# A change to a kernel

A Trainium2 kernel in raw Bass. Each change is traced through the code before it is run; then its result is given, and at the end why.

## The inputs

The reference program's inputs, by name, type and shape:

~~~text
x: float32 [2048, 256]
adj: float32 [2048, 2048]
L0_gnn_weight: float32 [256, 256]
L2_gnn_Wq: float32 [256, 256]
L2_gnn_bq: float32 [256]
L2_gnn_Wk: float32 [256, 256]
L2_gnn_bk: float32 [256]
L2_gnn_Wv: float32 [256, 256]
L2_gnn_bv: float32 [256]
L3_gnn_Wks: float32 [8, 256, 64]
L3_gnn_Wqs: float32 [8, 256, 64]
L3_gnn_Wvs: float32 [8, 256, 64]
L3_gnn_Wo: float32 [8, 64, 256]
~~~

## The kernel

This version passes the check below. Parts that the changes do not touch are left out, as marked.

~~~python
import concourse.bass as bass
from concourse import mybir
from contextlib import ExitStack
F32 = mybir.dt.float32
F32R = mybir.dt.float32r
I32 = mybir.dt.int32
ALU = mybir.AluOpType
ACT = mybir.ActivationFunctionType
AX = mybir.AxisListType
P = 128
N = 2048
D = 256
TILES = N // P
DC = D // P
BLK = 512
CHUNKS = N // BLK
SUB = BLK // P
HELD = 4
HEADS = 8
KD = 64
HK = HEADS * KD
LN_EPS = 1e-5
EDGE_EPS = 1e-12
ATT_SCALE = float(D) ** -0.5
HEAD_SCALE = float(KD) ** -0.5
IDENTITY_BIAS = 0.01
MASK_VAL = 1e16
LOWEST = -3.0e38
Z_LAG = 3
FLAG_STEPS = 10
NORMS_BOUND = (1e8 / (D * HEAD_SCALE)) ** 2
def active(t, lag, count=TILES):
    return not isinstance(t, int) or lag <= t < count + lag
def wait(eng, sem, value):
    if not isinstance(value, int) or value > 0:
        eng.wait_ge(sem, value)
def own_instruction(eng, held):
    eng.sem_inc(held, 1)
def over_tiles(eng, step, lag=0, count=TILES, peel=2, slots=2, tail=0):
    for t in range(peel):
        step(t, t % slots)
    with eng.Fori(peel // slots, (count - tail) // slots) as group:
        for s in range(slots):
            step(group * slots + s, s)
    for t in range(count - tail, count + lag):
        step(t, t % slots)
def loaded(t, s, slots=2):
    return (t - s) * (16 // slots) + 16
def tile_cols(t):
    return bass.ds(t * P, P)
def f32(ap):
    return ap.bitcast(F32)
def build(nc, x, xT, adj, adjT, adj_diag, w0, wqT, bq, wkT, bk, wvT, bv, hwk, hwq, hwv, hwvT, hwo, hwo_rows,
          ident_in, out):
    with ExitStack() as ctx:
        def sb(name, shape, dt=F32):
            return ctx.enter_context(nc.sbuf_tensor(name, shape, dt))
        def sem(name):
            return ctx.enter_context(nc.semaphore(name))
        X = sb("X", [P, TILES, D])
        XT = sb("XT", [P, DC, N])
        opA_hi = sb("opA_hi", [P, TILES, D], F32R)
        opA_lo = sb("opA_lo", [P, TILES, D], F32R)
        with nc.sbuf_tensor("opB_hi", [P, TILES, D], F32R) as opB_hi, \
                nc.sbuf_tensor("opB_lo", [P, TILES, D], F32R) as opB_lo, \
                nc.sbuf_tensor("edges", [P, CHUNKS, BLK], F32R) as edges:
            pass
        X2 = sb("X2", [P, TILES, D])
        incidences = sb("incidences", [P, 2, N])
        heads = sb("heads", [P, N])
        keyT_hi = sb("keyT_hi", [P, DC, N], F32R)
        keyT_lo = sb("keyT_lo", [P, DC, N], F32R)
        raw = sb("raw", [P, 2, N])
        part_hi = sb("part_hi", [P, CHUNKS, BLK], F32R)
        part_lo = sb("part_lo", [P, CHUNKS, BLK], F32R)
        w0_sb = sb("w0_sb", [P, DC, D])
        wqT_sb = sb("wqT_sb", [P, DC, D])
        wkT_sb = sb("wkT_sb", [P, DC, D])
        wvT_sb = sb("wvT_sb", [P, DC, D])
        bq_sb = sb("bq_sb", [P, DC])
        bk_sb = sb("bk_sb", [P, DC])
        bv_sb = sb("bv_sb", [P, D])
        stage = sb("stage", [P, 2, HK * D // P])
        wvo_sb = sb("wvo_sb", [P, DC, D])
        ident = sb("ident", [P, P])
        ident_r = sb("ident_r", [P, P], F32R)
        ones = sb("ones", [P, P])
        ones_r = sb("ones_r", [P, 1], F32R)
# ... lines 89 to 115 left out
        xT_tile = sb("xT_tile", [P, 2, DC, P])
# ... lines 117 to 131 left out
        psum = ctx.enter_context(nc.psum_tensor("psum", [P, 8, BLK], F32))
# ... lines 133 to 142 left out
        held_columns = bank[0][:, 0:2]
        edges_flat = edges[:, :, :].rearrange("p q n -> p (q n)")
        xw_out = [bank[(v + 2) % 4][:, 0:D] for v in range(4)]
        wvo_out = [bank[3][:, c * D:(c + 1) * D] for c in range(DC)]
        totals = bank[2][0:1, 0:4]
        acc_weighted = [wide[:, s, 0:D] for s in range(2)]
        rc_out = [wide[:, 2 + s, 0:P] for s in range(2)]
        inc = [incidences[:, k, :] for k in range(2)]
        HALF = N // 2
        xT_out1 = bank[0][:, 0:D].rearrange("p (c q) -> p c q", c=DC)
        key_out = bank[1][:, 0:D].rearrange("p (c q) -> p c q", c=DC)
        value_out = bank[2][:, 0:D]
        q_out = bank[3][:, 0:D].rearrange("p (c q) -> p c q", c=DC)
        xT_out2 = bank[3][:, D:2 * D].rearrange("p (c q) -> p c q", c=DC)
        attended = bank[2][:, 0:D]
        mixed = bank[2][:, D:2 * D]
        mixed_last = wide[:, 0, 0:D]
        def mixed_of(u):
            return mixed_last if isinstance(u, int) and u >= TILES - 3 else mixed
        ident_in_sem, x_in = sem("ident_in"), [sem(f"x_in{k}") for k in range(2)]
        xT_in, w_in, stage_vo_in, stage_qk_in = (sem(n) for n in ("xT_in", "w_in", "stage_vo_in", "stage_qk_in"))
        row_in = [sem(f"row_in{s}") for s in range(4)]
        row_summed, row_counted = sem("row_summed"), sem("row_counted")
        held_lo_done, held_summed, held_row, held_column, held_taken = (
            sem(n) for n in ("held_lo", "held_summed", "held_row", "held_column", "held_taken"))
        dve_held, pe_held = sem("dve_held"), sem("pe_held")
        consts, ones_ready, ident_ready = sem("consts"), sem("ones_ready"), sem("ident_ready")
        xw_done, wvo_ps, wvo_ready = sem("xw_done"), sem("wvo_ps"), sem("wvo_ready")
        norms_done, degree_step, flag_step = sem("norms_done"), sem("degree_step"), sem("flag_step")
        deg1_done, dinv_done, rcount_done = sem("deg1_done"), sem("dinv_done"), sem("rcount_done")
        z_hi, z_lo, totals_done = sem("z_hi"), sem("z_lo"), sem("totals_done")
        def named(prefix, names):
            return {n: sem(f"{prefix}_{n}") for n in names.split()}
        L0 = named("l0", "in0 in1 hi lo chunk_used acc branch y stats mv veps rstd xn")
        L1 = named("l1", "in0 in1 rc_diag rc_ps heads inc acc y stats mv veps rstd xn rows "
                         "signs xT_ps xT xT_all key_ps key_hi key_lo value_ps value value_hi value_lo")
        L2 = named("l2", "in0 in1 q_ps qf q_hi q_lo scores masked mx nmax exp tr_ps w_hi w_lo attended "
                         "rsum y stats mv veps rstd xn rows xT_ps xT xT_all mixed "
                         "y3 stats3 mv3 veps3 rstd3 out stored0 stored1")
        G = named("l3", "weights key_ps key_hi key_lo value_ps value_hi value_lo adj_in q_ps qf q_hi q_lo "
                        "scores penalty taken masked mx exp tr_ps w_hi w_lo attended rsum head head_t_ps head_t mixed "
                        "added stats mv veps rstd normed stored0 stored1 zeroed")
        head_wq, head_wk, head_wv = (stage[:, 0, k * DC * KD:(k + 1) * DC * KD].rearrange("p (c k) -> p c k", c=DC)
                                     for k in range(3))
        head_wo = stage[0:KD, 1, 0:D]
        head_key_hi, head_key_lo = keyT_hi[0:KD, 0, :], keyT_lo[0:KD, 0, :]
        head_value_hi, head_value_lo = opA_hi[:, :, 0:KD], opA_lo[:, :, 0:KD]
        head_qf, head_q_hi, head_q_lo = qf[0:KD, 0, :], q_hi[0:KD, 0, :], q_lo[0:KD, 0, :]
        head_key_out = wide[0:KD, :, :]
        head_value_out = [bank[2 + k][:, :].rearrange("p (t k) -> p t k", t=TILES // 2) for k in range(2)]
        head_q_out = bank[3][0:KD, 0:P]
        head_attended = bank[2][:, 0:KD]
        head_padded = vf[:, 0:P]
        head_T_out, head_T = bank[3][:, 0:P], qf[:, 1, :]
        head_mixed = bank[2][:, 0:D]
        scores_sb, adj_sb = raw[:, 0, :], raw[:, 1, :]
        def needed(eng):
            eng.wait_ge(flag_step, FLAG_STEPS)
            return eng.value_load(flag_int[0:1, 0:1], min_val=0, max_val=2 * N * N + 1) >= 1
        def heads_and_tiles(eng, per_head, per_tile):
            with eng.Fori(0, HEADS) as h:
                per_head(h)
                with eng.Fori(0, TILES) as t:
                    per_tile(h * TILES + t, t)
        def operand_tiles(t, s):
            if not isinstance(t, int) or t > HELD + 2:
                return [(t - Z_LAG, (s - Z_LAG) % 4)]
            return [(v, v) for v in {HELD: (0,), HELD + 1: (1,), HELD + 2: (2, 3)}.get(t, ())]
        def next_split(t, s):
            if not isinstance(t, int) or HELD + 2 <= t < TILES:
                return [(t - HELD, s, q) for q in range(CHUNKS)]
            return [(0, 0, q) for q in range(CHUNKS)] if t == 0 else [None] * CHUNKS
        def late_split(t):
            return [(1, 1, q) for q in range(CHUNKS) if t == q + 1] if isinstance(t, int) else []
        def score_order(u):
            return (0, 2, 1, 3) if isinstance(u, int) and u == 0 else range(CHUNKS)
# ... lines 219 to 222 left out
        def _(sp):
            def rows(t, s):
                wait(sp, row_summed, t - 3)
                wait(sp, row_counted, t - 3)
                held = isinstance(t, int) and t < HELD
                sp.dma_start(row_slot[s], (adjT if held else adj)[tile_cols(t), :]).then_inc(row_in[s], 16)
            over_tiles(sp, rows, peel=4, slots=4)
            def blocks0(n, s):
                if isinstance(n, int) and n < 2:
                    sp.wait_ge(row_summed, TILES - 3 + n)
                    sp.wait_ge(row_counted, TILES - 3 + n)
                wait(sp, L0["lo"], (n - 1) * CHUNKS)
                sp.dma_start(raw[:, s, :], adjT[tile_cols(n + HELD), :]).then_inc(L0[f"in{s}"], 16)
                if isinstance(n, int) and n < 2:
                    sp.wait_ge(row_summed, TILES - 1 + n)
                    sp.wait_ge(row_counted, TILES - 1 + n)
                    half = slice(n * TILES // 2, (n + 1) * TILES // 2)
                    sp.dma_start(X[:, half, :], x[:, half, :]).then_inc(x_in[n], 16)
                if isinstance(n, int) and n == 1:
                    for dst, src in later_weights:
                        sp.dma_start(dst, src).then_inc(w_in, 16)
            over_tiles(sp, blocks0, count=TILES - HELD)
            def blocks1(t, s):
                if isinstance(t, int) and t < 2:
                    sp.wait_ge(L0["lo"], (TILES - HELD - 1 + t) * CHUNKS)
                wait(sp, L1["inc"], (t - 1) * 2)
                wait(sp, L1["signs"], t - 1)
                sp.dma_start(raw[:, s, :], adjT[tile_cols(t), :]).then_inc(L1[f"in{s}"], 16)
            over_tiles(sp, blocks1)
            def attention(t, s):
                if active(t, 4):
                    u = t - 4
                    sp.wait_ge(L2["out"], u + 1)
                    sp.dma_start(out[tile_cols(u), :], out_tile[:, s, :]).then_inc(L2[f"stored{s}"], 16)
                if active(t, 0):
                    if isinstance(t, int) and t < 2:
                        sp.wait_ge(L1["inc"], (TILES - 1 + t) * 2)
                        sp.wait_ge(L1["signs"], TILES - 1 + t)
                    wait(sp, L2["tr_ps"], (t - 1) * CHUNKS)
                    sp.dma_start(raw[:, s, :], adj[tile_cols(t), :]).then_inc(L2[f"in{s}"], 16)
            over_tiles(sp, attention, lag=4, peel=4)
            for s in range(2):
                sp.wait_ge(L2[f"stored{s}"], 16 * TILES // 2)
            with sp.If(needed(sp)):
                def weights(h):
                    sp.wait_ge(G["added"], h * TILES + 1)
                    for dst, src in ((head_wq, hwq), (head_wk, hwk), (head_wv, hwv)):
                        sp.dma_start(dst, src.rearrange("p (c h k) -> p c h k", c=DC, h=HEADS)[:, :, h, :])\
                            .then_inc(G["weights"], 16)
                    sp.dma_start(head_wo, hwo_rows[bass.ds(h * KD, KD), :]).then_inc(G["weights"], 16)
                def adjacency(n, t):
                    sp.wait_ge(G["taken"], n + 1)
                    sp.dma_start(adj_sb, adj[tile_cols(t), :]).then_inc(G["adj_in"], 16)
                heads_and_tiles(sp, weights, adjacency)
                with sp.Fori(0, TILES // 2) as pair:
                    for s in range(2):
                        sp.wait_ge(G["normed"], pair * 2 + s + 1)
                        sp.dma_start(out[tile_cols(pair * 2 + s), :], out_tile[:, s, :])\
                            .then_inc(G[f"stored{s}"], 16)
                for s in range(2):
                    sp.wait_ge(G[f"stored{s}"], 16 * TILES // 2 + 16)
        @block.gpsimd
        def _(pool):
            nc.gpsimd.memset(minus_half[:, :], -0.5).then_inc(consts, 1)
            nc.gpsimd.memset(ones[:, :], 1.0).then_inc(consts, 1)
            nc.gpsimd.memset(sums[:, :], 0.0).then_inc(consts, 1)
            nc.gpsimd.memset(ln_eps[:, :], LN_EPS).then_inc(consts, 1)
            nc.gpsimd.memset(below_one[:, :], -(1.0 - 2.0 ** -24)).then_inc(consts, 1)
            pool.wait_ge(consts, 5)
            def degree(t, s):
                one = bass.ds(t, 1)
                if isinstance(t, int) and t < HELD:
                    pool.wait_ge(held_taken, t + 1)
                else:
                    pool.wait_ge(row_summed, t + 1)
                nc.gpsimd.tensor_tensor(deg1[:, one], deg[:, one], ones[:, 0:1], ALU.add).then_inc(deg1_done, 1)
                pool.wait_ge(deg1_done, t + 1)
                nc.gpsimd.tensor_tensor(dinv[:, one], deg1[:, one], minus_half[:, 0:1], ALU.pow)\
                    .then_inc(dinv_done, 1)
            over_tiles(pool, degree, peel=HELD)
            pool.wait_ge(degree_step, 1)
            nc.gpsimd.tensor_tensor(rcount[:, :], count_safe[:, :], minus_half[:, :], ALU.pow)\
                .then_inc(rcount_done, 1)
            def norm_scale(L, t, s):
                pool.wait_ge(L["mv"], t + 1)
                nc.gpsimd.tensor_tensor(veps[:, s, :], mv[:, s, 1:2], ln_eps[:, :], ALU.add).then_inc(L["veps"], 1)
                pool.wait_ge(L["veps"], t + 1)
                nc.gpsimd.tensor_tensor(rstd[:, s, :], veps[:, s, :], minus_half[:, 0:1], ALU.pow)\
                    .then_inc(L["rstd"], 1)
            def keep_rows(L, t, s):
                pool.wait_ge(L["xn"], t + 1)
                nc.gpsimd.tensor_copy((X2 if L is L1 else X)[:, t, :], xn[:, s, :]).then_inc(L["rows"], 1)
            def step0(t, s):
                norm_scale(L0, t, s)
            over_tiles(pool, step0)
            def step1(t, s):
                norm_scale(L1, t, s)
                keep_rows(L1, t, s)
                pool.wait_ge(L1["xT"], t + 1)
                nc.gpsimd.tensor_copy(XT[:, :, tile_cols(t)], xT_tile[:, s, :, :]).then_inc(L1["xT_all"], 1)
            over_tiles(pool, step1)
            def step2(t, s):
                if active(t, 1):
                    u = t - 1
                    pool.wait_ge(L2["mv3"], u + 1)
                    nc.gpsimd.tensor_tensor(veps3[:, :], mv3[:, 1:2], ln_eps[:, :], ALU.add)\
                        .then_inc(L2["veps3"], 1)
                    pool.wait_ge(L2["veps3"], u + 1)
                    nc.gpsimd.tensor_tensor(rstd3[:, :], veps3[:, :], minus_half[:, 0:1], ALU.pow)\
                        .then_inc(L2["rstd3"], 1)
                if active(t, 0):
                    norm_scale(L2, t, s)
                    keep_rows(L2, t, s)
                if active(t, 1):
                    u = t - 1
                    pool.wait_ge(L2["xT"], u + 1)
                    nc.gpsimd.tensor_copy(XT[:, :, tile_cols(u)], xT_tile[:, 1 - s, :, :]).then_inc(L2["xT_all"], 1)
            over_tiles(pool, step2, lag=1)
            with pool.If(needed(pool)):
                with pool.Fori(0, TILES) as t:
                    pool.wait_ge(G["mv"], t + 1)
                    nc.gpsimd.tensor_tensor(veps3[:, :], mv3[:, 1:2], ln_eps[:, :], ALU.add).then_inc(G["veps"], 1)
                    pool.wait_ge(G["veps"], t + 1)
                    nc.gpsimd.tensor_tensor(rstd3[:, :], veps3[:, :], minus_half[:, 0:1], ALU.pow)\
                        .then_inc(G["rstd"], 1)
        @block.scalar
        def _(act):
# ... lines 350 to 356 left out
            def degree(t, s):
                if isinstance(t, int) and t < HELD:
                    act.wait_ge(row_in[s], loaded(t, s, 4))
                    nc.scalar.activation(held_hi[t], row_slot[s], ACT.Copy).then_inc(row_summed, 1)
                elif active(t, 0):
                    act.wait_ge(row_in[s], loaded(t, s, 4))
                    wait(act, row_summed, t)
                    nc.scalar.activation(sign_out[:, :], row_slot[s], ACT.Copy,
# ... lines 365 to 376 left out
            def head_diagonal(t, s):
                wait(act, L1["rc_ps"], t - 1)
                nc.scalar.activation(diag_rc[:, s, :], ident[:, :], ACT.Copy, scale=rcount[:, bass.ds(t, 1)])\
                    .then_inc(L1["rc_diag"], 1)
            over_tiles(act, degree, lag=Z_LAG, peel=8, slots=4)
            act.wait_ge(row_summed, TILES)
            def weight_norms():
                act.wait_ge(L1["signs"], 4)
                act.wait_ge(stage_qk_in, 32)
                for s in range(2):
                    wait(act, norms_done, s)
                    nc.scalar.activation(sign_out[:, 0:HK * DC], stage[:, s, :], ACT.Square,
                                         accum_out=sums[:, 1 + s:2 + s]).then_inc(norms_done, 1)
                act.wait_ge(norms_done, 2)
            def split_hi(L, t, s, q):
                if q == 0:
                    act.wait_ge(L[f"in{s}"], loaded(t, s))
                wait(act, L["chunk_used"], (t - 1) * CHUNKS + q + 1)
                nc.scalar.activation(part_hi[:, q, :], raw[:, s, q * BLK:(q + 1) * BLK], ACT.Copy)\
                    .then_inc(L["hi"], 1)
            def step0(t, s):
                if isinstance(t, int) and t == HELD:
                    act.wait_ge(rcount_done, 1)
                    for k in range(2):
                        head_diagonal(k, k)
                for chunk in next_split(t, s):
                    if chunk:
                        split_hi(L0, *chunk)
                if isinstance(t, int) and 1 <= t <= HELD:
                    u = t - 1
                    act.wait_ge(L0["acc"], u + 1)
                    wait(act, L0["y"], u)
                    nc.scalar.activation(branch[:, :], held_acc[u], ACT.Relu, scale=dinv[:, u:u + 1])\
                        .then_inc(L0["branch"], 1)
                for chunk in late_split(t):
                    split_hi(L0, *chunk)
                if isinstance(t, int) and t == 1:
                    act.wait_ge(wvo_ready, DC)
                    for k, src in ((0, hwq), (1, hwk)):
                        act.dma_start(stage[:, k, :], src).then_inc(stage_qk_in, 16)
            over_tiles(act, step0, lag=2, peel=HELD + 2)
            act.wait_ge(w_in, 16 * len(later_weights))
            def queries_hi(t):
                act.wait_ge(L2["qf"], DC * (t + 1))
                wait(act, L2["scores"], t * CHUNKS)
                nc.scalar.activation(q_hi[:, :, :], qf[:, :, :], ACT.Copy).then_inc(L2["q_hi"], 1)
            def step1(t, s):
                for q in range(CHUNKS):
                    if q == 1 and isinstance(t, int) and t == TILES + 1:
                        queries_hi(0)
                    if q == 0 and active(t, 3):
                        w = t - 3
                        act.wait_ge(L1["xT_ps"], w + 1)
                        wait(act, L1["value_ps"], w - 1)
                        wait(act, L1["xT_all"], w - 1)
                        nc.scalar.activation(xT_tile[:, 1 - s, :, :], xT_out1, ACT.Copy).then_inc(L1["xT"], 1)
                    if q == 1 and active(t, 0):
                        act.wait_ge(L1[f"in{s}"], loaded(t, s))
                        wait(act, L1["signs"], t)
                        nc.scalar.activation(sign_out[:, :], raw[:, s, :], ACT.Sign, bias=below_one[:, :],
                                             accum_out=signs[:, bass.ds(t, 1)]).then_inc(L1["signs"], 1)
                    if q == 1 and active(t, 0, TILES - 2):
                        head_diagonal(t + 2, s)
                    if q == 2 and active(t, 3):
                        w = t - 3
                        act.wait_ge(L1["key_ps"], w + 1)
                        for c in range(DC):
                            nc.scalar.activation(keyT_hi[:, c, tile_cols(w)], key_out[:, c, :], ACT.Identity,
                                                 bias=bk_sb[:, c:c + 1]).then_inc(L1["key_hi"], 1)
                        act.wait_ge(L1["value"], w + 1)
                        nc.scalar.activation(opA_hi[:, w, :], vf[:, :], ACT.Copy).then_inc(L1["value_hi"], 1)
                if isinstance(t, int) and t == 3:
                    weight_norms()
            over_tiles(act, step1, lag=3, peel=4, tail=2)
            def weights_hi(u, q):
                act.wait_ge(L2["tr_ps"], u * CHUNKS + q + 1)
                wait(act, L2["attended"], (u - 1) * CHUNKS + q + 1)
                nc.scalar.activation(part_hi[:, q, :], bank[q % 2][:, :], ACT.Copy).then_inc(L2["w_hi"], 1)
            def step2(t, s):
                if active(t, 2):
                    weights_hi(t - 2, 0)
                    weights_hi(t - 2, 1)
                if isinstance(t, int) and t == 1:
                    queries_hi(1)
                if active(t, 1):
                    u = t - 1
                    act.wait_ge(L2["nmax"], u + 1)
                    wait(act, L2["rsum"], u - 1)
                    nc.scalar.activation(raw[:, 1 - s, :], raw[:, 1 - s, :], ACT.Exp, bias=nmax[:, 1 - s, :],
                                         accum_out=wsum[:, 1 - s, :]).then_inc(L2["exp"], 1)
                if active(t, 0) and not (isinstance(t, int) and t < 2):
                    queries_hi(t)
                if active(t, 2):
                    weights_hi(t - 2, 2)
                if active(t, 3):
                    u = t - 3
                    act.wait_ge(L2["xT_ps"], u + 1)
                    wait(act, L2["mixed"], u - 1)
                    wait(act, L2["xT_all"], u - 1)
                    act.wait_ge(L2["qf"], DC * (t + 1) if active(t, 0) else DC * TILES)
                    nc.scalar.activation(xT_tile[:, 1 - s, :, :], xT_out2, ACT.Copy).then_inc(L2["xT"], 1)
                if active(t, 2):
                    weights_hi(t - 2, 3)
            over_tiles(act, step2, lag=3, peel=4)
            with act.If(needed(act)):
                def head_operands(h):
                    act.wait_ge(G["key_ps"], h + 1)
                    nc.scalar.activation(head_key_hi, head_key_out, ACT.Copy).then_inc(G["key_hi"], 1)
                    act.wait_ge(G["value_ps"], h + 1)
                    for k in range(2):
                        nc.scalar.activation(head_value_hi[:, k * TILES // 2:(k + 1) * TILES // 2, :],
                                             head_value_out[k], ACT.Copy).then_inc(G["value_hi"], 1)
# ... lines 489 to 501 left out
        def _(dve):
            def held_to_row(r):
                dve.wait_ge(held_summed, r + 1)
                nc.vector.tensor_reduce(out=held_rows, in_=held_rows_out.rearrange("p w (k i) -> p w i k", i=P),
                                        axis=AX.X, op=ALU.add).then_inc(held_row, 1)
            def held_to_columns(r):
                dve.wait_ge(held_column, r + 1)
                nc.vector.tensor_copy(deg_count[:, :, r], held_columns).then_inc(held_taken, 1)
            def degree(t, s):
# ... lines 511 to 517 left out
                elif active(t, 0):
                    dve.wait_ge(row_in[s], loaded(t, s, 4))
                    wait(dve, row_counted, t)
                    nc.vector.tensor_scalar(part_lo[:, :, :].rearrange("p q n -> p (q n)"), row_slot[s], 0.0, 0.0,
# ... lines 522 to 534 left out
            nc.vector.tensor_scalar(count_safe[:, :], count[:, :], EDGE_EPS ** 2, None, ALU.max)\
                .then_inc(degree_step, 1)
            def split_lo(L, t, s, q):
                dve.wait_ge(L["hi"], t * CHUNKS + q + 1)
                nc.vector.tensor_tensor(part_lo[:, q, :], raw[:, s, q * BLK:(q + 1) * BLK], f32(part_hi[:, q, :]),
                                        ALU.subtract).then_inc(L["lo"], 1)
            def statistics(L, u, b):
                dve.wait_ge(L["y"], u + 1)
                nc.vector.bn_stats(stats[:, b, :], ysum[:, b, :]).then_inc(L["stats"], 1)
                dve.wait_ge(L["stats"], u + 1)
                wait(dve, L["rstd"], u - 1)
                own_instruction(dve, dve_held)
                nc.vector.bn_aggr(mv[:, b, :], stats[:, b, :]).then_inc(L["mv"], 1)
            def norm(L, u, b):
                dve.wait_ge(L["rstd"], u + 1)
                if L is not L0:
                    wait(dve, L["rows"], u - 1)
                normed = X[:, u, :] if L is L0 else xn[:, b, :]
                nc.vector.tensor_scalar(normed, ysum[:, b, :], mv[:, b, 0:1], rstd[:, b, :],
                                        ALU.subtract, ALU.mult).then_inc(L["xn"], 1)
            def incidence(t, s, k):
                cols = slice(k * HALF, (k + 1) * HALF)
                part = raw[:, s, cols]
                if k == 0:
                    dve.wait_ge(L1[f"in{s}"], loaded(t, s))
                    dve.wait_ge(L1["rc_ps"], t + 1)
                nc.vector.scalar_tensor_tensor(
                    heads[:, cols].rearrange("p (j i) -> p j i", i=P), part.rearrange("p (j i) -> p j i", i=P), 0.0,
                    rc_out[s].rearrange("p (o i) -> p o i", o=1).broadcast_to([P, HALF // P, P]),
                    ALU.is_gt, ALU.mult).then_inc(L1["heads"], 1)
                dve.wait_ge(L1["heads"], t * 2 + k + 1)
                nc.vector.tensor_tensor(inc[s][:, cols], part, heads[:, cols], ALU.add).then_inc(L1["inc"], 1)
            def step0(t, s):
                for q, chunk in enumerate(next_split(t, s)):
                    if chunk:
                        split_lo(L0, *chunk)
                    if q == 1 and active(t, 2):
                        norm(L0, t - 2, s)
                if isinstance(t, int) and t == TILES:
                    incidence(0, 0, 0)
                if active(t, 1):
                    b, u = 1 - s, t - 1
                    if not (isinstance(u, int) and u < HELD):
                        dve.wait_ge(L0["acc"], u + 1)
                        wait(dve, L0["y"], u)
                        nc.vector.tensor_scalar(branch[:, :], acc_weighted[b], dinv[:, bass.ds(u, 1)], 0.0,
                                                ALU.mult, ALU.max).then_inc(L0["branch"], 1)
                    if isinstance(t, int) and t == 1:
                        dve.wait_ge(x_in[0], 16)
                    if isinstance(t, int) and t == HELD + 1:
                        dve.wait_ge(x_in[1], 16)
                    dve.wait_ge(L0["branch"], u + 1)
                    nc.vector.tensor_tensor(ysum[:, b, :], branch[:, :], X[:, u, :], ALU.add).then_inc(L0["y"], 1)
                    statistics(L0, u, b)
                for chunk in late_split(t):
                    split_lo(L0, *chunk)
                if isinstance(t, int) and t == TILES:
                    incidence(0, 0, 1)
            over_tiles(dve, step0, lag=2, peel=HELD + 2)
            dve.wait_ge(rcount_done, 1)
            nc.vector.tensor_tensor(head_sum[:, :], count[:, :], rcount[:, :], ALU.mult).then_inc(degree_step, 1)
            dve.wait_ge(degree_step, 2)
            nc.vector.tensor_tensor(edge_deg[:, :], head_sum[:, :], deg[:, :], ALU.add).then_inc(degree_step, 1)
            dve.wait_ge(degree_step, 3)
            nc.vector.reciprocal(redge[:, :], edge_deg[:, :]).then_inc(degree_step, 1)
            dve.wait_ge(w_in, 16 * len(later_weights))
            def full_edges():
                dve.wait_ge(L1["signs"], TILES)
                nc.vector.tensor_scalar(diag_sign[:, :], diag[:, :], 1.0 - 2.0 ** -24, None, ALU.is_gt)\
                    .then_inc(flag_step, 1)
                nc.vector.tensor_scalar(diag_least[:, :], diag[:, :], 1.0 - 2.0 ** -24, None, ALU.is_ge)\
                    .then_inc(flag_step, 1)
                dve.wait_ge(flag_step, 2)
                nc.vector.tensor_tensor(diag_sign[:, :], diag_sign[:, :], diag_least[:, :], ALU.add)\
                    .then_inc(flag_step, 1)
                dve.wait_ge(flag_step, 3)
                nc.vector.tensor_tensor(signs[:, :], signs[:, :], diag_sign[:, :], ALU.subtract).then_inc(flag_step, 1)
                dve.wait_ge(flag_step, 4)
                nc.vector.tensor_scalar(signs[:, :], signs[:, :], float(N), None, ALU.add).then_inc(flag_step, 1)
                dve.wait_ge(flag_step, 5)
                nc.vector.reduce_sum(sums[:, 0:1], signs[:, :], axis=AX.X).then_inc(flag_step, 1)
            def mask_scores(u, b, n, q):
                dve.wait_ge(L2["scores"], u * CHUNKS + n + 1)
                own_instruction(dve, dve_held)
                part = raw[:, b, q * BLK:(q + 1) * BLK]
                nc.vector.tensor_tensor_reduce(out=part, in0=wide[:, q, :], in1=part, scale=2.0,
                                               scalar=LOWEST, op0=ALU.add, op1=ALU.max,
                                               accum_out=mx[:, q:q + 1]).then_inc(L2["masked"], 1)
            def queries(t):
                dve.wait_ge(L2["q_ps"], t + 1)
                wait(dve, L2["q_hi"], t)
                wait(dve, L2["q_lo"], t)
                for c in range(DC):
                    nc.vector.tensor_scalar(qf[:, c, :], q_out[:, c, :], bq_sb[:, c:c + 1], ATT_SCALE / 2,
                                            ALU.add, ALU.mult).then_inc(L2["qf"], 1)
            def queries_lo(t):
                dve.wait_ge(L2["q_hi"], t + 1)
                nc.vector.tensor_tensor(q_lo[:, :, :], qf[:, :, :], f32(q_hi[:, :, :]), ALU.subtract)\
                    .then_inc(L2["q_lo"], 1)
            def step1(t, s):
                if isinstance(t, int) and t == TILES + 1:
                    queries(0)
                for q in range(CHUNKS):
                    if q % 2 == 1 and active(t, 0) and not (isinstance(t, int) and t == 0):
                        incidence(t, s, q // 2)
                    if q == 1 and isinstance(t, int) and t == TILES + 1:
                        queries_lo(0)
                        full_edges()
                    if q == 1 and isinstance(t, int) and t == TILES + 2:
                        dve.wait_ge(L2["in0"], 16)
                        for n, chunk in enumerate(score_order(0)[:3]):
                            mask_scores(0, 0, n, chunk)
                        queries(1)
                    if q == 0 and active(t, 2):
                        wait(dve, L1["xT_ps"], t - 3)
                        norm(L1, t - 2, s)
                    if q == 2 and active(t, 3):
                        w = t - 3
                        dve.wait_ge(L1["value_ps"], w + 1)
                        wait(dve, L1["value_hi"], w)
                        wait(dve, L1["value_lo"], w)
                        nc.vector.tensor_tensor(vf[:, :], value_out, bv_sb[:, :], ALU.add).then_inc(L1["value"], 1)
                        dve.wait_ge(L1["key_hi"], DC * w + DC)
                        for c in range(DC):
                            nc.vector.scalar_tensor_tensor(keyT_lo[:, c, tile_cols(w)], key_out[:, c, :],
                                                           bk_sb[:, c:c + 1], f32(keyT_hi[:, c, tile_cols(w)]),
                                                           ALU.add, ALU.subtract).then_inc(L1["key_lo"], 1)
                        dve.wait_ge(L1["value_hi"], w + 1)
                        nc.vector.tensor_tensor(opA_lo[:, w, :], vf[:, :], f32(opA_hi[:, w, :]), ALU.subtract)\
                            .then_inc(L1["value_lo"], 1)
                if active(t, 1):
                    b, u = 1 - s, t - 1
                    dve.wait_ge(L1["acc"], u + 1)
                    nc.vector.scalar_tensor_tensor(ysum[:, b, :], acc_weighted[b], redge[:, bass.ds(u, 1)],
                                                   X[:, u, :], ALU.mult, ALU.add).then_inc(L1["y"], 1)
                    statistics(L1, u, b)
            over_tiles(dve, step1, lag=3, peel=4)
# ... lines 672 to 683 left out
            def weights_lo(u, q):
                dve.wait_ge(L2["w_hi"], u * CHUNKS + q + 1)
                nc.vector.tensor_tensor(part_lo[:, q, :], bank[q % 2][:, :], f32(part_hi[:, q, :]),
                                        ALU.subtract).then_inc(L2["w_lo"], 1)
            def step2(t, s):
                if isinstance(t, int) and t == 2:
                    needs_general_path()
                def layer3_sum(u):
                    dve.wait_ge(L2["mixed"], u + 1)
                    nc.vector.tensor_tensor(y3[:, :], mixed_of(u), xn[:, s, :], ALU.add).then_inc(L2["y3"], 1)
                    dve.wait_ge(L2["y3"], u + 1)
                    nc.vector.bn_stats(stats3[:, :], y3[:, :]).then_inc(L2["stats3"], 1)
                    dve.wait_ge(L2["stats3"], u + 1)
                    own_instruction(dve, dve_held)
                    nc.vector.bn_aggr(mv3[:, :], stats3[:, :]).then_inc(L2["mv3"], 1)
                def layer2_sum(u, b):
                    dve.wait_ge(L2["attended"], (u + 1) * CHUNKS)
                    dve.wait_ge(L2["exp"], u + 1)
                    nc.vector.reciprocal(rsum[:, :], wsum[:, b, :]).then_inc(L2["rsum"], 1)
                    dve.wait_ge(L2["rsum"], u + 1)
                    nc.vector.scalar_tensor_tensor(ysum[:, b, :], attended, rsum[:, :], X2[:, u, :],
                                                   ALU.mult, ALU.add).then_inc(L2["y"], 1)
                last_weights = isinstance(t, int) and t == TILES + 1
                if active(t, 4) and not last_weights:
# ... lines 708 to 723 left out
                if active(t, 1):
                    b, u = 1 - s, t - 1
                    dve.wait_ge(L2[f"in{b}"], loaded(u, b))
                    wait(dve, L2["mx"], u)
                    for n, q in enumerate(score_order(u)):
# ... lines 729 to 752 left out
            with dve.If(needed(dve)):
                dve.wait_ge(L2["out"], TILES)
                dve.wait_ge(L2["xT_all"], TILES)
                dve.wait_ge(L2["stored0"], 16 * TILES // 2)
                dve.wait_ge(L2["stored1"], 16 * TILES // 2)
# ... lines 758 to 760 left out
                dve.wait_ge(G["taken"], 1)
                nc.vector.memset(mx[:, :], 0.0).then_inc(G["added"], 1)
                def head_operands(h):
                    dve.wait_ge(G["key_hi"], h + 1)
# ... lines 765 to 772 left out
                def tile(n, t):
# ... lines 774 to 780 left out
                    dve.wait_ge(G["penalty"], 2 * n + 1)
                    nc.vector.tensor_scalar(adj_sb, adj_sb, -1.0, 1.0, ALU.mult, ALU.add).then_inc(G["penalty"], 1)
                    dve.wait_ge(G["scores"], n + 1)
                    dve.wait_ge(G["penalty"], 2 * n + 2)
                    nc.vector.scalar_tensor_tensor(scores_sb, adj_sb, -MASK_VAL,
                                                   wide[:, :, :].rearrange("p q n -> p (q n)"),
                                                   ALU.mult, ALU.add).then_inc(G["taken"], 1)
                    dve.wait_ge(G["taken"], n + 2)
                    on_diagonal = scores_sb[:, tile_cols(t)]
                    nc.vector.scalar_tensor_tensor(on_diagonal, ident[:, :], IDENTITY_BIAS, on_diagonal,
                                                   ALU.mult, ALU.add).then_inc(G["masked"], 1)
                    dve.wait_ge(G["masked"], n + 1)
                    nc.vector.reduce_max(nmax[:, 1, :], scores_sb, axis=AX.X).then_inc(G["mx"], 1)
# ... lines 794 to 805 left out
                    dve.wait_ge(G["mixed"], n + 1)
                    nc.vector.tensor_tensor(X[:, t, :], X[:, t, :], head_mixed, ALU.add).then_inc(G["added"], 1)
                heads_and_tiles(dve, head_operands, tile)
                dve.wait_ge(G["added"], HEADS * TILES + 1)
                for s in range(2):
                    dve.sem_inc(G[f"stored{s}"], 16)
# ... lines 812 to 823 left out
        def _(pe):
# ... lines 825 to 837 left out
            def held_turn(r):
                pe.wait_ge(held_row, r + 1)
                for w in range(2):
                    last = nc.tensor.matmul(held_columns[:, w:w + 1], held_rows[:, w, :], ones[0:1, 0:1],
                                            start=True, stop=True)
                last.then_inc(held_column, 1)
# ... lines 844 to 883 left out
                    last = nc.tensor.matmul(held_acc[r], lo, opA_hi[:, v, :], start=False, stop=v == TILES - 1)
                    if v == TILES - 1:
                        last.then_inc(L0["acc"], 1)
            def weighted_sum(t, s, q):
                pe.wait_ge(L0["lo"], t * CHUNKS + q + 1)
                for k in range(SUB):
                    j = q * SUB + k
                    hi, lo = (part[:, q, k * P:(k + 1) * P] for part in (part_hi, part_lo))
                    nc.tensor.matmul(acc_weighted[s], hi, opA_hi[:, j, :], start=j == 0, stop=False)
                    nc.tensor.matmul(acc_weighted[s], hi, opA_lo[:, j, :], start=False, stop=False)
                    last = nc.tensor.matmul(acc_weighted[s], lo, opA_hi[:, j, :], start=False, stop=False)
                last.then_inc(L0["chunk_used"], 1)
            def head_columns(t, s):
                pe.wait_ge(L1["rc_diag"], t + 1)
                wait(pe, L1["heads"], (t - 1) * 2)
                nc.tensor.matmul(rc_out[s], ones[:, :], diag_rc[:, s, :], start=True, stop=True)\
                    .then_inc(L1["rc_ps"], 1)
            def incidence_sum(t, s, q):
                if q % 2 == 0:
                    pe.wait_ge(L1["inc"], t * 2 + q // 2 + 1)
                for k in range(SUB):
                    j = q * SUB + k
                    last = nc.tensor.matmul(acc_weighted[s], inc[s][:, j * P:(j + 1) * P], X[:, j, :],
                                            start=j == 0, stop=j == TILES - 1)
                if q == CHUNKS - 1:
                    last.then_inc(L1["acc"], 1)
            def step0(t, s):
                if isinstance(t, int) and t < HELD:
                    return
                pe.wait_ge(L0["branch"], t - HELD + 1 if isinstance(t, int) and t < HELD + 2 else t - 1)
                for q in range(CHUNKS):
                    weighted_sum(t - HELD, s, q)
                nc.tensor.matmul(acc_weighted[s], ident_r[:, :], opA_hi[:, t, :], start=False, stop=False)
                nc.tensor.matmul(acc_weighted[s], ident_r[:, :], opA_lo[:, t, :], start=False, stop=True)\
                    .then_inc(L0["acc"], 1)
                if isinstance(t, int) and t == HELD + 1:
                    for k in range(2):
                        head_columns(k, k)
            over_tiles(pe, step0, peel=HELD + 2)
            pe.wait_ge(w_in, 16 * len(later_weights))
            def queries(t):
                wait(pe, L2["qf"], DC * t)
                if active(t, 4):
                    pe.wait_ge(L2["xT"], t - 3)
                for o in range(DC):
                    for c in range(DC):
                        last = nc.tensor.matmul(q_out[:, o, :], wqT_sb[:, c, o * P:(o + 1) * P],
                                                XT[:, c, tile_cols(t)], start=c == 0, stop=c == DC - 1)
                last.then_inc(L2["q_ps"], 1)
            def scores(u, q):
                for c in range(DC):
                    keys = slice(q * BLK, (q + 1) * BLK)
                    nc.tensor.matmul(wide[:, q, :], q_hi[:, c, :], keyT_hi[:, c, keys], start=c == 0, stop=False)
                    nc.tensor.matmul(wide[:, q, :], q_hi[:, c, :], keyT_lo[:, c, keys], start=False, stop=False)
                    last = nc.tensor.matmul(wide[:, q, :], q_lo[:, c, :], keyT_hi[:, c, keys],
                                            start=False, stop=c == DC - 1)
                last.then_inc(L2["scores"], 1)
            def step1(t, s):
                if isinstance(t, int) and t == TILES + 1:
                    pe.wait_ge(L2["q_lo"], 1)
                    pe.wait_ge(L1["y"], TILES - 1)
                    pe.wait_ge(L1["key_lo"], DC * (TILES - 4))
                    scores(0, 0)
                    scores(0, 2)
                for q in range(CHUNKS):
                    if q == 1 and isinstance(t, int) and t == TILES:
                        pe.wait_ge(L1["xT_all"], 1)
                        queries(0)
                    if q == 1 and isinstance(t, int) and t == TILES + 1:
                        pe.wait_ge(L1["y"], TILES)
                        scores(0, 1)
                        pe.wait_ge(L1["xT_all"], 2)
                        queries(1)
                    if active(t, 0):
                        if q == 0:
                            if isinstance(t, int) and t < 2:
                                pe.wait_ge(L0["branch"], TILES - 1 + t)
                            wait(pe, L1["y"], t - 1)
                        if isinstance(t, int) and t == 0:
                            pe.wait_ge(L0["xn"], (q + 1) * SUB)
                        incidence_sum(t, s, q)
                        if q == CHUNKS - 1 and active(t, 0, TILES - 2):
                            head_columns(t + 2, s)
                    if q == 0 and active(t, 2):
                        v = t - 2
                        pe.wait_ge(L1["xn"], v + 1)
                        wait(pe, L1["xT"], v)
                        for c in range(DC):
                            last = nc.tensor.transpose(xT_out1[:, c, :], xn[:, s, c * P:(c + 1) * P], ident[:, :])
                        last.then_inc(L1["xT_ps"], 1)
                    if q == 2 and active(t, 2):
                        v = t - 2
                        pe.wait_ge(L1["xT"], v + 1)
                        wait(pe, L1["key_lo"], DC * v)
                        wait(pe, L1["value"], v)
                        for o in range(DC):
                            for c in range(DC):
                                last = nc.tensor.matmul(key_out[:, o, :], wkT_sb[:, c, o * P:(o + 1) * P],
                                                        xT_tile[:, s, c, :], start=c == 0, stop=c == DC - 1)
                        last.then_inc(L1["key_ps"], 1)
                        for c in range(DC):
                            last = nc.tensor.matmul(value_out, xT_tile[:, s, c, :], wvT_sb[:, c, :],
                                                    start=c == 0, stop=c == DC - 1)
                        last.then_inc(L1["value_ps"], 1)
# ... lines 988 to 990 left out
            pe.wait_ge(L1["value_lo"], TILES)
            pe.wait_ge(L1["xT_all"], TILES)
            def step2(t, s):
                if isinstance(t, int) and t == 2:
# ... lines 995 to 1006 left out
                def transpose_weights(q):
                    if q == 0:
                        pe.wait_ge(L2["exp"], v + 1)
                    wait(pe, L2["w_lo"], v * CHUNKS + q - 1)
                    for k in range(SUB):
                        j = q * SUB + k
                        last = nc.tensor.transpose(bank[q % 2][:, k * P:(k + 1) * P],
                                                   raw[:, s, j * P:(j + 1) * P], ident[:, :])
                    last.then_inc(L2["tr_ps"], 1)
# ... lines 1016 to 1032 left out
                def transpose_rows(u):
                    pe.wait_ge(L2["xn"], u + 1)
                    wait(pe, L2["xT"], u)
                    pe.wait_ge(L2["qf"], DC * t if active(t, 0) else DC * TILES)
                    for c in range(DC):
                        last = nc.tensor.transpose(xT_out2[:, c, :], xn[:, 1 - s, c * P:(c + 1) * P], ident[:, :])
                    last.then_inc(L2["xT_ps"], 1)
                def mix(u):
                    pe.wait_ge(L2["xT"], u + 1)
                    wait(pe, L2["y3"], u)
                    if mixed_of(u) is mixed:
# ... lines 1044 to 1072 left out
            with pe.If(needed(pe)):
                def head_operands(h):
                    pe.wait_ge(G["added"], h * TILES + 1)
                    pe.wait_ge(G["weights"], h * 64 + 64)
                    for q in range(CHUNKS):
# ... lines 1078 to 1089 left out
                def tile(n, t):
                    pe.wait_ge(G["added"], n + 1)
                    for c in range(DC):
                        last = nc.tensor.matmul(head_q_out, head_wq[:, c, :], XT[:, c, tile_cols(t)],
# ... lines 1094 to 1127 left out
def kernel(x, adj, L0_gnn_weight, L2_gnn_Wq, L2_gnn_bq, L2_gnn_Wk, L2_gnn_bk, L2_gnn_Wv, L2_gnn_bv,
# ... lines 1129 to 1133 left out
    def chunked(w):
        w = np.asarray(w)
        return w.reshape(-1, P, w.shape[1]).transpose(1, 0, 2)
    def heads_side_by_side(w):
        return np.asarray(w).transpose(1, 0, 2).reshape(D, HK)
    arrays = dict(
        x=x.reshape(TILES, P, D).transpose(1, 0, 2),
        xT=chunked(x.T),
# ... lines 1142 to 1158 left out
    args = {name: nc.dram_tensor(f"{name}_dram", a.shape, mybir.dt.from_np(a.dtype), kind="ExternalInput").ap()
            for name, a in arrays.items()}
    out = nc.dram_tensor("out_dram", (N, D), F32, kind="ExternalOutput").ap()
# ... lines 1162 to 1165 left out
~~~

## The check

Each version is built for the chip and then run in the instruction-level simulator with its race detector on. The run must end, and the outputs must be finite and agree with the reference within bounds. A version can fail by a data race, a semaphore race, a deadlock, NaN or inf, wrong values, a read of memory that it has not written, or a refusal by the build. The simulator fills memory that was never written with NaN and refuses most reads of bytes that still belong to an earlier tile. The race detector takes semaphore waits and drains, with what follows from them, as order. Queue order serves between TensorE's matmuls and transposes, except in the row-tile case below; on another engine it does not order a compute instruction's write after an earlier compute instruction's read, whatever the distance. It also counts as data races, when nothing orders them, two engines on one PSUM bank and 32-partition quadrant, reads included; two matmuls from different row tiles of one tiling mode into one bank and quadrant; and two Pool instructions in which different Q7 cores both read or both write the same 16 partitions, the cores being counted from each operand's start partition. A wait on an engine's compute instruction covers its earlier compute instructions. Most reads of SBUF or PSUM bytes last written under another tensor's name are refused, padding included.

## Change 1, to the kernel above

~~~diff
--- before.py
+++ after.py
@@ -62,12 +62,11 @@
         opA_hi = sb("opA_hi", [P, TILES, D], F32R)
         opA_lo = sb("opA_lo", [P, TILES, D], F32R)
         with nc.sbuf_tensor("opB_hi", [P, TILES, D], F32R) as opB_hi, \
-                nc.sbuf_tensor("opB_lo", [P, TILES, D], F32R) as opB_lo, \
-                nc.sbuf_tensor("edges", [P, CHUNKS, BLK], F32R) as edges:
+                nc.sbuf_tensor("opB_lo", [P, TILES, D], F32R) as opB_lo:
             pass
         X2 = sb("X2", [P, TILES, D])
         incidences = sb("incidences", [P, 2, N])
-        heads = sb("heads", [P, N])
+        edges = sb("edges", [P, CHUNKS, BLK], F32R)
         keyT_hi = sb("keyT_hi", [P, DC, N], F32R)
         keyT_lo = sb("keyT_lo", [P, DC, N], F32R)
         raw = sb("raw", [P, 2, N])
@@ -165,7 +164,7 @@
         row_summed, row_counted = sem("row_summed"), sem("row_counted")
         held_lo_done, held_summed, held_row, held_column, held_taken = (
             sem(n) for n in ("held_lo", "held_summed", "held_row", "held_column", "held_taken"))
-        dve_held, pe_held = sem("dve_held"), sem("pe_held")
+        dve_held, pe_held, pool_held = sem("dve_held"), sem("pe_held"), sem("pool_held")
         consts, ones_ready, ident_ready = sem("consts"), sem("ones_ready"), sem("ident_ready")
         xw_done, wvo_ps, wvo_ready = sem("xw_done"), sem("wvo_ps"), sem("wvo_ready")
         norms_done, degree_step, flag_step = sem("norms_done"), sem("degree_step"), sem("flag_step")
@@ -245,7 +244,7 @@
             def blocks1(t, s):
                 if isinstance(t, int) and t < 2:
                     sp.wait_ge(L0["lo"], (TILES - HELD - 1 + t) * CHUNKS)
-                wait(sp, L1["inc"], (t - 1) * 2)
+                wait(sp, L1["inc"], (t - 1) * 32)
                 wait(sp, L1["signs"], t - 1)
                 sp.dma_start(raw[:, s, :], adjT[tile_cols(t), :]).then_inc(L1[f"in{s}"], 16)
             over_tiles(sp, blocks1)
@@ -256,7 +255,7 @@
                     sp.dma_start(out[tile_cols(u), :], out_tile[:, s, :]).then_inc(L2[f"stored{s}"], 16)
                 if active(t, 0):
                     if isinstance(t, int) and t < 2:
-                        sp.wait_ge(L1["inc"], (TILES - 1 + t) * 2)
+                        sp.wait_ge(L1["inc"], (TILES - 1 + t) * 32)
                         sp.wait_ge(L1["signs"], TILES - 1 + t)
                     wait(sp, L2["tr_ps"], (t - 1) * CHUNKS)
                     sp.dma_start(raw[:, s, :], adj[tile_cols(t), :]).then_inc(L2[f"in{s}"], 16)
@@ -312,15 +311,29 @@
             def keep_rows(L, t, s):
                 pool.wait_ge(L["xn"], t + 1)
                 nc.gpsimd.tensor_copy((X2 if L is L1 else X)[:, t, :], xn[:, s, :]).then_inc(L["rows"], 1)
+            def add_weights(t, s):
+                for k in range(2):
+                    cols = slice(k * HALF, (k + 1) * HALF)
+                    pool.wait_ge(L1["heads"], t * 2 + k + 1)
+                    own_instruction(pool, pool_held)
+                    pool.dma_start(inc[s][:, cols], raw[:, s, cols], accum_op=ALU.add).then_inc(L1["inc"], 16)
             def step0(t, s):
+                if isinstance(t, int) and t == TILES - 1:
+                    add_weights(0, 0)
                 norm_scale(L0, t, s)
-            over_tiles(pool, step0)
+            over_tiles(pool, step0, tail=2)
             def step1(t, s):
-                norm_scale(L1, t, s)
-                keep_rows(L1, t, s)
-                pool.wait_ge(L1["xT"], t + 1)
-                nc.gpsimd.tensor_copy(XT[:, :, tile_cols(t)], xT_tile[:, s, :, :]).then_inc(L1["xT_all"], 1)
-            over_tiles(pool, step1)
+                if active(t, 2):
+                    keep_rows(L1, t - 2, s)
+                if active(t, 3):
+                    u = t - 3
+                    pool.wait_ge(L1["xT"], u + 1)
+                    nc.gpsimd.tensor_copy(XT[:, :, tile_cols(u)], xT_tile[:, 1 - s, :, :]).then_inc(L1["xT_all"], 1)
+                if active(t, 0) and not (isinstance(t, int) and t == 0):
+                    add_weights(t, s)
+                if active(t, 1):
+                    norm_scale(L1, t - 1, 1 - s)
+            over_tiles(pool, step1, lag=3, peel=4)
             def step2(t, s):
                 if active(t, 1):
                     u = t - 1
@@ -559,11 +572,9 @@
                     dve.wait_ge(L1[f"in{s}"], loaded(t, s))
                     dve.wait_ge(L1["rc_ps"], t + 1)
                 nc.vector.scalar_tensor_tensor(
-                    heads[:, cols].rearrange("p (j i) -> p j i", i=P), part.rearrange("p (j i) -> p j i", i=P), 0.0,
+                    inc[s][:, cols].rearrange("p (j i) -> p j i", i=P), part.rearrange("p (j i) -> p j i", i=P), 0.0,
                     rc_out[s].rearrange("p (o i) -> p o i", o=1).broadcast_to([P, HALF // P, P]),
                     ALU.is_gt, ALU.mult).then_inc(L1["heads"], 1)
-                dve.wait_ge(L1["heads"], t * 2 + k + 1)
-                nc.vector.tensor_tensor(inc[s][:, cols], part, heads[:, cols], ALU.add).then_inc(L1["inc"], 1)
             def step0(t, s):
                 for q, chunk in enumerate(next_split(t, s)):
                     if chunk:
@@ -900,7 +911,7 @@
                     .then_inc(L1["rc_ps"], 1)
             def incidence_sum(t, s, q):
                 if q % 2 == 0:
-                    pe.wait_ge(L1["inc"], t * 2 + q // 2 + 1)
+                    pe.wait_ge(L1["inc"], t * 32 + (q // 2) * 16 + 16)
                 for k in range(SUB):
                     j = q * SUB + k
                     last = nc.tensor.matmul(acc_weighted[s], inc[s][:, j * P:(j + 1) * P], X[:, j, :],
~~~

### Trace

1. Hunks in order.
- Allocation: `edges` leaves the closed `with` block, and `heads` goes away. `edges`, [P, 4, 512], takes its place after `incidences`.
- A new semaphore `pool_held`.
- `blocks1` and `attention` on SP: `L1["inc"]` thresholds go from units of 2 per tile to 32.
- Pool: `add_weights` issues two accumulating DMAs per tile, from `raw[:, s, cols]` into `inc[s][:, cols]`, each adding 16 to `L1["inc"]`. `step0` calls it for tile 0 and uses `tail=2`. `step1` becomes a skewed loop with lag 3 and peel 4.
- DVE `incidence`: the product goes straight into `inc[s]`; the wait on `heads` and the add go away.
- PE `incidence_sum`: waits for `t * 32 + (q // 2) * 16 + 16`.

2. Space. Before, opB_hi (16 KiB), opB_lo (16 KiB) and edges (8 KiB) were overlaid by X2, incidences and heads, 40 KiB in all. Now the block holds 32 KiB, overlaid by X2 and incidences, and edges (4·512·4 = 8192 bytes) sits where heads (2048·4 = 8192) sat. The total is unchanged. `edges_flat` still resolves, as `edges` is a live name in the function. Its bytes are no longer rewritten under the name heads.

3. Is the accumulating DMA legal? Source and destination are both F32, in SBUF, [128, 1024]. The Trainium skill's DMA page allows accumulate only on the GpSimd path, and `pool.dma_start(...)` is that path. Each destination element is named once. Its warning concerns other accesses of the same bytes: the earlier writer of `inc[s][:, cols]` is the DVE product, covered by `pool.wait_ge(L1["heads"], t * 2 + k + 1)`. The two halves are disjoint columns. The sum product + raw equals the old raw + product.

4. Does the source have its data and keep it? DVE waited for `L1[f"in{s}"]` at k = 0 before its product, and the Pool's heads wait carries that. SP reloads `raw[:, s, :]` for tile t after `wait(sp, L1["inc"], (t - 1) * 32)`, meant to say that tiles 0..t-2 are finished. Whether it says that depends on which increments make up the count, taken up in step 7.

5. Does tile 0 deadlock in `step0`? Pool peels 0 and 1, loops groups 1 to 6 (tiles 2..13), then runs 14 and 15 as integers. At 15 it waits for heads 1 and 2. DVE gives these at its step 16: `incidence(0, 0, 0)`, then branch, y and statistics for 15, then `incidence(0, 0, 1)`. Before that DVE step 16 needs `norm(L0, 14)`, with rstd 15, which Pool gave at its step 14. `statistics` for u = 15 waits for rstd 14, already met. Pool then runs `norm_scale(L0, 15)`, and DVE step 17 gets rstd 16. The heads increments also need rc_ps 1, issued by PE at HELD + 1. This order runs through.

6. Does the skewed `step1` deadlock? Take t = 5, s = 1.
- `keep_rows` for 3 needs xn 4, from DVE step 5 with rstd 4, given in Pool step 4.
- xT for tile 2 needs count 3, from ACT step 5; its xT_ps 3 came from PE step 4, which needed inc of tile 4, issued in Pool step 4.
- `add_weights(5, 1)` needs heads 11 and 12, at DVE q = 1 and 3 of step 5. rc_ps 6 came from PE step 3, and value_ps 3 from PE step 4.
- `norm_scale` for 4 needs mv 5, at the end of DVE step 5, from acc 5.

First trips: t = 0 does nothing; t = 1 does weights 1 and norm 0; t = 2 adds rows 0; t = 3 adds xT 0. Last: t = 16 does rows 14, xT 13, norm 15; t = 17 rows 15, xT 14; t = 18 xT 15. Each helper runs 16 times, with slot parities matching (t - 2 with s, t - 1 and t - 3 with 1 - s). PE's `queries(0)` at step 16 needs xT_all 1 and `queries(1)` at 17 needs 2, both long met. No cycle appears.

7. What does a count on `L1["inc"]` prove? For tile 0 the Pool runs: wait heads 1, `own_instruction`, DMA k = 0 (+16), wait heads 2, `own_instruction`, DMA k = 1 (+16). Nothing between the two waits for the first DMA's completion. The heads waits concern only DVE, and DVE's k = 1 product waits for nothing from the first DMA. `pool_held` is incremented on the Pool sequencer and no printed line waits on it. So both DMAs can be in flight.
PE waits for 0·32 + 0 + 16 = 16 before reading columns 0..1023. The Trainium skill's DMA page says that two DMAs in flight on one semaphore can fill such a count between them, and that sharing a queue does not order their completion. Eight engine increments of each DMA reach 16 while half 0 is unfinished.

8. Does something at a further distance order them? At a middle trip, t = 6, PE waits for 208 for half 0 and 224 for half 1. The DMA of (6, 1) is issued after heads 14. Neither that heads increment nor `incidence(6, s, 1)` depends on inc 208, as rc_ps 7 needs only tile 4's sums. The count 208 is open to DMA (6, 1).
Across tiles, DMA (6, 0) may be in flight beside (5, 1): heads 13 needs rc_ps 7, after `incidence_sum` of tile 4, with nothing of tile 5 landed by that condition. So even the whole-tile waits at SP, such as `(t - 1) * 32`, are open to a later tile's increments. At t = 15 PE waits for 496 and 512; only 512, the total of 32 DMAs, is unambiguous.

9. Did the old form have this? There each increment came from a DVE instruction in one in-order stream, by 1, so a count named one instruction. The surviving DMA streams use one semaphore per slot (`in0`, `in1`, `row_in[s]`) or wait only for a whole batch, such as `h * 64 + 64`. The new stream has neither form.

10. Remaining: is `inc[s]` overwritten too early? DVE's product for t + 2 waits for rc_ps t + 3, which PE issues after `incidence_sum(t)`. If the counts held, PE's own inc waits would also cover the DMA. Removing the heads wait loses nothing else, since no DVE read of `heads` remains. `xT_tile`, xn and veps slots keep their waits: `wait(act, L1["xT_all"], w - 1)`, `L["rows"]`, and mv before veps.

11. Weighing. Space, operands, the values in the intended order, and progress hold up. The fault is the single `L1["inc"]` shared by unordered DMA completions with intermediate thresholds, certain in the code's order relations from tile 0 on. The resulting early read by PE of `inc[0]`, against a DMA still writing, is its consequence. The first report is expected to be that the wait for 16 can be met by different increments: a semaphore race. The main doubt is whether the detector orders DMAs of one Pool queue.

Verdict before the run: it fails with a semaphore race (chance of passing: 17 in 100).

### Result

The version failed with a semaphore race.

~~~text
SemaphoreRace: PE (I-3258) waits for semaphore $154 l1_inc >= 16, which can be met by Pool (I-466) (incremented it to 16) and also by Pool (I-469) (incremented it to 32): on hardware the wait may pass after either.
~~~

## Trying a fix

Steps 7 and 8 found this. PE I-3258's `l1_inc >= 16` is met by Pool I-466 or I-469, the k = 0 and k = 1 DMAs of `add_weights(0, 0)`. Each slot and half needs its own semaphore, and the SP waits on `L1["inc"]` must follow.

~~~diff
--- before.py
+++ after.py
@@ -174,5 +174,5 @@
             return {n: sem(f"{prefix}_{n}") for n in names.split()}
         L0 = named("l0", "in0 in1 hi lo chunk_used acc branch y stats mv veps rstd xn")
-        L1 = named("l1", "in0 in1 rc_diag rc_ps heads inc acc y stats mv veps rstd xn rows "
+        L1 = named("l1", "in0 in1 rc_diag rc_ps heads inc00 inc01 inc10 inc11 acc y stats mv veps rstd xn rows "
                          "signs xT_ps xT xT_all key_ps key_hi key_lo value_ps value value_hi value_lo")
         L2 = named("l2", "in0 in1 q_ps qf q_hi q_lo scores masked mx nmax exp tr_ps w_hi w_lo attended "
@@ -245,5 +245,6 @@
                 if isinstance(t, int) and t < 2:
                     sp.wait_ge(L0["lo"], (TILES - HELD - 1 + t) * CHUNKS)
-                wait(sp, L1["inc"], (t - 1) * 32)
+                for k in range(2):
+                    wait(sp, L1[f"inc{s}{k}"], (t - s) * 8)
                 wait(sp, L1["signs"], t - 1)
                 sp.dma_start(raw[:, s, :], adjT[tile_cols(t), :]).then_inc(L1[f"in{s}"], 16)
@@ -256,5 +257,6 @@
                 if active(t, 0):
                     if isinstance(t, int) and t < 2:
-                        sp.wait_ge(L1["inc"], (TILES - 1 + t) * 32)
+                        for k in range(2):
+                            sp.wait_ge(L1[f"inc{s}{k}"], 16 * TILES // 2)
                         sp.wait_ge(L1["signs"], TILES - 1 + t)
                     wait(sp, L2["tr_ps"], (t - 1) * CHUNKS)
@@ -317,5 +319,6 @@
                     pool.wait_ge(L1["heads"], t * 2 + k + 1)
                     own_instruction(pool, pool_held)
-                    pool.dma_start(inc[s][:, cols], raw[:, s, cols], accum_op=ALU.add).then_inc(L1["inc"], 16)
+                    pool.dma_start(inc[s][:, cols], raw[:, s, cols], accum_op=ALU.add)\
+                        .then_inc(L1[f"inc{s}{k}"], 16)
             def step0(t, s):
                 if isinstance(t, int) and t == TILES - 1:
@@ -912,5 +915,5 @@
             def incidence_sum(t, s, q):
                 if q % 2 == 0:
-                    pe.wait_ge(L1["inc"], t * 32 + (q // 2) * 16 + 16)
+                    pe.wait_ge(L1[f"inc{s}{q // 2}"], loaded(t, s))
                 for k in range(SUB):
                     j = q * SUB + k
~~~

Tile t + 2's DMA on a semaphore follows its heads increment, which needs rc_ps t + 3, issued by PE after both waits of tile t. SP's waits precede the `raw` load on which tile t's product depends; the final counts are 128. Three semaphores more are needed: counted from $154 over the printed names, the last would be $247, below 256 unless left-out code takes several. A second fault behind the first is the other, moderate risk. Chance of passing: 82 in 100.

The patched version failed with a data race.

~~~text
RaceCondition: Single-core race (core 0)
READ(redge) without proper synchronization with prior op WRITE(redge) which is DVE instruction #174, but this READ is only synchronized with DVE instructions through #173.
Prior Instruction I-1786 : DVE Reciprocal wait:S[degree_step]>=3 out=[dt.float32@redge_set:[[16, 128], [1, 16]]] in=[dt.float32@edge_deg_set:[[16, 128], [1, 16]]]  update:S[degree_step]++1
Current Instruction I-1793 : DVE TensorScalarPtr wait:S[l1_acc]>=1 out=[dt.float32@ysum_set:[[512, 128], [1, 256]]] in=[dt.float32@psum_set:[[4096, 128], [1, 256]], dt.float32@redge_set:[[16, 128], [1, 1]], dt.float32@X_set:[[4096, 128], [1, 256]]] op0=AluOpType.mult reverse0=False op1=AluOpType.add reverse1=False apply_transpose=False is_tensor_scalar_addr=False is_scalar_tensor_tensor=True is_tensor_tensor_scan=False negate_second_output=False  update:S[l1_y]++1
~~~

### A second try, on top of the first

The semaphore race is gone; a fault it hid now shows. I-1793, the L1 `ysum` product of tile 0 (`l1_acc >= 1`), reads `redge`, written by DVE #174, I-1786 `reciprocal`, while the read is ordered only after #173. The reciprocal waits for `degree_step >= 3` and raises it to 4, and no printed DVE line waits for that. Before change 1, `incidence(1, ...)` waited for DVE's own `L1["heads"]` in step t = 1, after the reciprocal and before the read; that wait covered it. The change removed it with the add. The repair here can be a DVE wait for `degree_step` 4; directly after its producer, one wait serves all sixteen tiles. Other printed DVE reuses in `step1` keep waits: `ysum` and `mv` by y and stats, `vf` by value_lo, `inc[s]` by rc_ps.

~~~diff
--- before.py
+++ after.py
@@ -612,4 +612,5 @@
             dve.wait_ge(degree_step, 3)
             nc.vector.reciprocal(redge[:, :], edge_deg[:, :]).then_inc(degree_step, 1)
+            dve.wait_ge(degree_step, 4)
             dve.wait_ge(w_in, 16 * len(later_weights))
             def full_edges():
~~~

The printed increments of `degree_step` are one by `count_safe`, then `head_sum`, `edge_deg` and `redge`, so 4 names the reciprocal and the wait depends only on instructions already issued; it cannot deadlock. It also covers every earlier DVE instruction for the L1 loop. The risk left is another same-engine order that the removed heads waits gave, likely in a left-out line; none was found in the printed ones. Chance of passing: 80 in 100.

The patched version passed the check.

The run confirms both patches together (not run on a chip): one semaphore per slot and half, and the wait for `degree_step` 4. The patched version cures both faults and keeps the accumulating DMAs and PE's start on a half tile. It takes three further semaphores. The SP waits were mended with the rest; no run tested their hunks alone.

## Why change 1 failed

Two rules decide. By the Trainium skill's DMA page, DMAs in flight on one semaphore can fill an intermediate count between them; before, DVE raised it by one, in order. The check does not take DVE queue order as order for a read after a write; the removed heads waits had given it.

A chip could be harmed by the first: PE could read columns 0 to 1023 of `inc[0]` before the weights have been added there. For the second, the two products of `incidence(1, ...)` stand in DVE's queue between the `reciprocal` and the read of `redge`, and where such a stale read was measured on trn2, one intervening DVE instruction removed it. The wait for `degree_step` 4 therefore mainly supplies the order that the check demands.

The trace in hindsight. The forecast was right, and by the true cause. Step 7 decided it, with step 8 extending it to later tiles.

Step 10 is false: "Removing the heads wait loses nothing else". That wait also covered the earlier `reciprocal` into `redge`. The first try cured the semaphore race, and its run then reported this second fault, which the patched version closes with one wait.

The result settles step 11's doubt for this wait: the checker does not take the increments of these two DMAs of Pool's queue as ordered.

To carry over. When compute increments become DMA completions, check for each wait that every increment it does not count is ordered after the wait, or after all the increments that it counts. For each same-engine wait that the change removes, list which earlier writes it also covered.
